# A change to a kernel

A Trainium2 kernel in raw Bass. Each change is traced through the code before it is run; then its result is given, and at the end why.

## The inputs

From the reference program:

~~~python
kernel_name = 'mk_gnn_resnorm_d4_gnn_r32_991eb0'
~~~

The reference program's inputs, by name, type and shape:

~~~text
x: float32 [3125, 64]
src: int32 [103125]
dst: int32 [103125]
edge_attr_10: float32 [103125, 10]
edge_attr_64: float32 [103125, 64]
node_vec: float32 [3125]
L0_gnn_W_curv: float32 [64, 1]
L0_gnn_b_curv: float32 [64]
L0_gnn_W_lin: float32 [64, 64]
L0_gnn_b_lin: float32 [64]
L1_gnn_u: float32 [128, 64]
L1_gnn_W1: float32 [192, 64]
L1_gnn_b1: float32 [64]
L1_gnn_W2: float32 [64, 64]
L1_gnn_b2: float32 [64]
L2_gnn_conv_wl: float32 [5, 64, 128]
L2_gnn_conv_bl: float32 [5, 64]
L2_gnn_conv_wr: float32 [5, 64, 64]
L2_gnn_ln_g: float32 [5, 64]
L2_gnn_ln_b: float32 [5, 64]
L2_gnn_adapter_w: float32 [64, 64]
L2_gnn_adapter_b: float32 [64]
L2_gnn_mlp_w1: float32 [256, 64]
L2_gnn_mlp_b1: float32 [256]
L2_gnn_mlp_ln_g: float32 [256]
L2_gnn_mlp_ln_b: float32 [256]
L2_gnn_mlp_w2: float32 [64, 256]
L2_gnn_mlp_b2: float32 [64]
L3_gnn_W_edge: float32 [10, 64]
L3_gnn_b_edge: float32 [64]
L3_gnn_W1: float32 [64, 64]
L3_gnn_b1: float32 [64]
L3_gnn_W2: float32 [64, 64]
L3_gnn_b2: float32 [64]
L3_gnn_bn_gamma: float32 [64]
L3_gnn_bn_beta: float32 [64]
~~~

## The kernel

This version passes the check below. Parts that the changes do not touch are left out, as marked.

~~~python
from contextlib import ExitStack
import concourse.bass as bass
from concourse import mybir
F32 = mybir.dt.float32
BF16 = mybir.dt.bfloat16
I32 = mybir.dt.int32
ALU = mybir.AluOpType
ACT = mybir.ActivationFunctionType
AX = mybir.AxisListType.X
P = 128
D = 64
N = 3125
NB = 125
NA = N // NB
E = 103125
TC = 27
NCH = 30
T = TC * NCH
EP = P * T
W1 = TC + 1
# ... lines 21 to 23 left out
GR = 3
NG = TC // GR
# ... lines 26 to 32 left out
def bc(ap, shape):
    return ap.to_broadcast(list(shape))
class Chain:
    def __init__(self, eng, sem, base=0):
        self.eng, self.sem, self.base, self.n = eng, sem, base, 0
    def __call__(self, ins):
        self.n += 1
        ins.then_inc(self.sem, 1)
        self.eng.wait_ge(self.sem, self.base + self.n)
def pieces(total, step):
    return [(i, min(step, total - i)) for i in range(0, total, step)]
class Linear:
# ... lines 45 to 52 left out
    def pe(self, pe, nc, ps_turn, ps_out, held_tiles, ident, L=0):
        i = 0
        for src in self.sources:
            k = src.shape[2]
            for a0, n in pieces(NA, TG):
# ... lines 58 to 60 left out
                for j in range(n):
                    ins = nc.tensor.transpose(ps_turn[0:k, i % 2, j * NB:(j + 1) * NB], src[:, a0 + j, :],
# ... lines 63 to 66 left out
        for i, (a0, n) in enumerate(self.groups):
            if i >= 2:
                pe.wait_ge(self.added, L * len(self.groups) + self.made0 + i - 1)
            for j in range(n):
                for s, (src, w) in enumerate(zip(self.sources, self.weights)):
                    k = src.shape[2]
                    ins = nc.tensor.matmul(ps_out[0:NB, i % 2, j * self.width:(j + 1) * self.width],
# ... lines 74 to 93 left out
class Norm:
    def __init__(self, shared, stat, repeats=1):
        self.var_ready, self.root_ready = shared["sems"]
        self.start, self.stat = shared["count"], stat
        shared["count"] += repeats
    def dve(self, dve, nc, link, y, scratch, L=0):
# ... lines 100 to 114 left out
    LINKS = 7
# ... lines 116 to 137 left out
class Carry:
    LINKS = 2
# ... lines 140 to 144 left out
    def pe(self, pe, nc, ps_carry, tails, carry_t, carry, carry_from, ident, tails_sem, tails_value, L):
# ... lines 146 to 150 left out
        for i, (a0, n) in enumerate(pieces(NA, TG)):
            if i >= 2:
                pe.wait_ge(self.taken, L * (self.reads * NGT) + self.reads * (i - 1))
            for j in range(n):
                ins = nc.tensor.matmul(ps_carry[0:NB, i % 2, j * P:(j + 1) * P], carry_from[:, a0 + j, :], carry[:],
                                       start=True, stop=True)
            ins.then_inc(self.brought, 1)
    def dve(self, dve, nc, link, ps_carry, tails_t, carry_t, carry, carry_mask, agg, no_carry, L):
# ... lines 159 to 167 left out
        for i, (a0, n) in enumerate(pieces(NA, TG)):
            dve.wait_ge(self.brought, L * NGT + i + 1)
            got = ps_carry[0:NB, i % 2, 0:n * P].rearrange("p (a f) -> p a f", f=P)
            at = slice(a0, a0 + n)
# ... lines 172 to 179 left out
def program(nc, t, out):
    top = ExitStack()
    def sem(name):
        return top.enter_context(nc.semaphore(name))
    def tiles(ctx, stage):
        def sb(name, shape, dt=F32):
            return ctx.enter_context(nc.sbuf_tensor(f"{stage}_{name}", list(shape), dt))
        def ps(name, shape, dt=F32):
            return ctx.enter_context(nc.psum_tensor(f"{stage}_{name}", list(shape), dt))
# ... lines 189 to 196 left out
    with top:
        sb, _ = tiles(top, "all")
        sb_top = sb
        ident = sb("ident", [P, P])
        later = sb("later", [P, P])
# ... lines 202 to 208 stand in the diff
        carry_from = sb("carry_from", [P, NA, NB])
        no_carry = sb("no_carry", [NB, NA])
        end_row = sb("end_row", [NB, NA], I32)
        has_in = sb("has_in", [NB, NA])
        in_share = sb("in_share", [NB, NA])
        out_share = sb("out_share", [NB, NA])
        h = sb("h", [NB, NA, D])
        stat = sb("stat", [NB, 4, NA])
# ... lines 217 to 220 left out
        with ExitStack() as ctx:
            sb, ps = tiles(ctx, "prep")
# ... lines 223 to 234 stand in the diff
            prev_f = sb("prev_f", [P, 1])
# ... lines 236 to 249 stand in the diff
            first_row = sb("first_row", [NB, NA], I32)
            xc = sb("xc", [NB, NA, D + 1])
# ... lines 252 to 268 stand in the diff
            zeros_stored, head_got, head_put, cont_made, cont_rows = (
                sem(n) for n in ("zeros_stored", "head_got", "head_put", "cont_made", "cont_rows"))
            FZ = T * (D + 1) // 15
            first_flat = first_rows[0:EP, :].rearrange("(p t) d -> p (t d)", t=T)
            assert FZ <= 2 * TROWS and T * (D + 1) % 30 == 0
# ... lines 274 to 280 stand in the diff
                    sp.dma_start(curv[:], t["node_vec"].rearrange("(b a) -> b a", a=NA)).then_inc(x_loaded, 16)
                    sp.dma_start(h[:].rearrange("b a d -> b (a d)"), nodes(t["x"])).then_inc(x_loaded, 16)
                    sp.wait_ge(const_done, 2)
                    sp.dma_start(prev_last[1:P, :], t["dst_pad"][0:P - 1, T - 1:T],
# ... lines 285 to 300 left out
                def _(pool):
                    nc.gpsimd.iota(grid[:], [[1, P]], base=0, channel_multiplier=-1).then_inc(iota_done, 1)
                    nc.gpsimd.iota(count_i[:], [[1, P]], base=0, channel_multiplier=0).then_inc(iota_done, 1)
                    nc.gpsimd.iota(lane_i[:], [[1, 1]], base=0, channel_multiplier=1).then_inc(iota_done, 1)
# ... lines 305 to 312 left out
                    pool.indirect_dma_start(head[:], None, xc_rows,
                                            bass.IndirectOffsetOnAxis(ap=ends_i[:, 1, 0:1], axis=0)).then_inc(head_got, 16)
# ... lines 315 to 322 stand in the diff
                def _(dve):
                    link = Chain(dve, chain)
# ... lines 325 to 336 left out
                    link(v.tensor_copy(curv_part[:, 0, :], curv[:]))
                    link(v.tensor_tensor(curv_rest[:], curv[:], curv_part[:, 0, :], ALU.subtract))
# ... lines 339 to 351 stand in the diff
                    link(v.tensor_copy(keep[:, :, 1:W1], work2[:].rearrange("p (c t) -> p c t", t=TC)))
                    link(v.tensor_scalar(keep_big[:], keep[:], 2.0, -1.0, ALU.mult, ALU.add))
                    link(v.tensor_scalar(keep_big[:], keep_big[:], BIG, None, ALU.mult))
# ... lines 355 to 357 left out
                    link(v.tensor_tensor(spans[:], dst_f[:, 0:1], dst_f[:, T - 1:T], ALU.is_equal))
                    v.tensor_tensor(cont[:], cont[:], spans[:], ALU.mult).then_inc(cont_made, 1)
                    dve.wait_ge(cont_rows, 1)
# ... lines 361 to 403 stand in the diff
                    link(v.tensor_scalar(nwork[:, 0, :], end_f[:], 1.0 / T, 0.5 / T - 0.5, ALU.mult, ALU.add))
                    link(v.tensor_scalar(nwork[:, 0, :], nwork[:, 0, :], ROUND, ROUND, ALU.add, ALU.subtract))
                    link(v.tensor_scalar(nwork[:, 1, :], nwork[:, 0, :], float(T), None, ALU.mult))
# ... lines 407 to 410 left out
                    v.tensor_scalar(nwork[:, 2, :], nwork[:, 2, :], 1.0, None, ALU.subtract).then_inc(keys, 1)
                    for i, (a0, n) in enumerate(pieces(NA, TG)):
                        dve.wait_ge(keyed, i + 1)
                        v.tensor_scalar(carry_from[:, a0:a0 + n, :],
                                        ps_misc[:, i % 2, 0:n * NB].rearrange("p (a b) -> p a b", b=NB),
                                        lane[:], None, ALU.is_equal).then_inc(key_used, 1)
# ... lines 417 to 459 stand in the diff
                                     start=True, stop=True).then_inc(offsets, 1)
                    pe.wait_ge(keys, 1)
                    for i, (a0, n) in enumerate(pieces(NA, TG)):
                        if i >= 2:
                            pe.wait_ge(key_used, i - 1)
                        for j in range(n):
                            ins = nc.tensor.matmul(ps_misc[:, i % 2, j * NB:(j + 1) * NB],
# ... lines 467 to 481 stand in the diff
            filled = sb("filled", [P, 2, TC, CF])
            fill_in = sb("fill_in", [P, CF * W1])
            fill_keep = sb("fill_keep", [P, CF * W1], BF16)
            fill_out = sb("fill_out", [P, CF * W1])
            w_curv = sb("w_curv", [P, D])
            b_curv = sb("b_curv", [P, D])
# ... lines 488 to 499 stand in the diff
            in3, keep3, out3 = (a[:].rearrange("p (f t) -> p f t", t=W1) for a in (fill_in, fill_keep, fill_out))
            fill_loaded = [sem(f"fill_loaded{k}") for k in range(2)]
            edge_loaded = [sem(f"edge_loaded{k}") for k in range(2)]
            curv_loaded, fill_turned, fill_masked, fill_scanned = (
                sem(n) for n in ("curv_loaded", "fill_turned", "fill_masked", "fill_scanned"))
            wchain, arg_ready, gate_ready, rows_made = (sem(n) for n in ("wchain", "arg_ready", "gate_ready", "rows_made"))
# ... lines 506 to 511 stand in the diff
                def _(sp):
                    sp.dma_start(w_curv[:], bc(t["w_curv"], [P, D])).then_inc(curv_loaded, 16)
                    sp.dma_start(b_curv[:], bc(t["b_curv"], [P, D])).then_inc(curv_loaded, 16)
                    sp.wait_ge(curv_loaded, 32)
                    sp.sem_inc(fill_turned, 2)
                    sp.sem_inc(same_free, 2)
                    first_by_part = first_rows[0:EP, :].rearrange("(p t) d -> p t d", t=T)
                    edge_by_part = t["edge64"].rearrange("(p t) d -> p t d", t=T)
                    with sp.Fori(0, NCH // 2) as g:
                        for k in range(2):
                            sp.wait_ge(fill_turned, g * 2 + (k + 1))
                            sp.dma_start(filled[:, k, :, :], first_by_part[:, bass.ds((g * 2 + k) * TC, TC), :]
                                         ).then_inc(fill_loaded[k], 16)
                            sp.wait_ge(same_free, g * 2 + (k + 1))
                            sp.dma_start(rows[:, k, :, D:2 * D], edge_by_part[:, bass.ds((g * 2 + k) * TC, TC), :]
# ... lines 527 to 553 stand in the diff
                    link = Chain(dve, wchain)
                    dve.wait_ge(curv_loaded, 32)
                    dve.sem_inc(fill_scanned, 1)
# ... lines 557 to 578 stand in the diff
                            dve.wait_ge(sent[k], g + 1)
                            v.tensor_tensor(to_row[:, k, :], src_f[:, bass.ds(c * TC, TC)], diff[:],
                                            ALU.subtract).then_inc(index_ready, 1)
                            dve.wait_ge(fill_masked, c + 1)
                            dve.wait_ge(fill_turned, c + 3)
                            link(v.tensor_copy(in3[:, :, 0:1], out3[:, :, TC:W1]))
                            v.tensor_tensor_scan(fill_out[:], fill_keep[:], fill_in[:], 0.0, ALU.mult,
# ... lines 586 to 592 stand in the diff
                                            bc(w_curv[:].unsqueeze(2), [P, D, TC]), ALU.mult).then_inc(rows_made, 1)
                            dve.wait_ge(rows_made, c * 2 + 1)
                            v.tensor_tensor(gate[:], gate[:], bc(b_curv[:].unsqueeze(2), [P, D, TC]),
                                            ALU.add).then_inc(arg_ready, 1)
                            dve.wait_ge(gate_ready, c + 1)
                            v.tensor_tensor(rows[:, k, :, 0:D].rearrange("p t f -> p f t"), gate[:], out3[:, 0:D, 1:W1],
# ... lines 599 to 631 stand in the diff
                        for k in range(2):
                            c = g * 2 + k
                            pool.wait_ge(index_ready, c + 1)
                            for i in range(TC):
                                if i % GR == 0:
                                    pool.wait_ge(sums_held, c * NG + (i // GR + 1))
                                pool.wait_ge(table_done[i % NT], c * (16 * TC // NT) + 16 * (i // NT + 1))
                                pool.sem_inc(pool_stepped, 1)
                                pool.indirect_dma_start(
                                    tables[i % NT], bass.IndirectOffsetOnAxis(ap=to_row[:, k, i:i + 1], axis=0),
                                    sums[:, k, i, :], None, compute_op=ALU.add).then_inc(table_done[i % NT], 16)
# ... lines 643 to 648 left out
        with ExitStack() as ctx:
            sb, ps = tiles(ctx, "nodes01")
# ... lines 651 to 673 left out
            with nc.Block() as block:
                @block.sync
                def _(sp):
# ... lines 677 to 690 left out
                def _(dve):
# ... lines 692 to 723 left out
                def _(act):
                    lin0.act(act, nc, ps_turn, held)
                    act.wait_ge(gelu_in, 1)
                    nc.scalar.activation(y2[:], y[:], ACT.Gelu).then_inc(gelu_out, 1)
                    norm0.act(act, nc)
                    lin1.act(act, nc, ps_turn, held)
                    lin2.act(act, nc, ps_turn, held)
                    norm1.act(act, nc)
                    adapt.act(act, nc, ps_turn, held)
                @block.tensor
                def _(pe):
# ... lines 735 to 745 left out
        with ExitStack() as ctx:
            sb, ps = tiles(ctx, "sage")
# ... lines 748 to 766 left out
            with nc.Block() as block:
                @block.vector
                def _(dve):
                    nc.vector.memset(run_max[:], 0.0).then_inc(sage_zeroed, 1)
                    nc.vector.memset(run_sum[:], 0.0).then_inc(sage_zeroed, 1)
                    dve.wait_ge(sage_zeroed, 2)
                @block.sync
                def _(sp):
                    for k in range(2):
                        sp.sem_inc(pass2.used[k], 1)
# ... lines 777 to 784 left out
                    both = sb("both", [P, TC, 2 * D])
# ... lines 786 to 789 left out
                        def _(sp):
                            sp.dma_start(w_agg[:], t["w_agg"][bass.ds(L * (2 * D), 2 * D), :]).then_inc(layer_loaded, 16)
                            sp.dma_start(w_self[:], t["w_self"][bass.ds(L * D, D), :]).then_inc(layer_loaded, 16)
                            sp.dma_start(vecs[:], bc(t["conv_vecs"][bass.ds(L, 1), :, :], [NB, 3, D])).then_inc(layer_loaded, 16)
                            pass2.load_indices(sp, t["src_pad"], index, L)
                            sp.wait_ge(layer_loaded, L * 48 + 48)
                            sp.sem_inc(pass2.sp_done, 1)
# ... lines 797 to 857 left out
                        def _(sp):
                            sp.wait_ge(silu_out, L * 2 + 2)
                            sp.dma_start(nodes(h_rows[0:N, :]), hl[:].rearrange("b a d -> b (a d)")).then_inc(h_put2, 16)
                            sp.wait_ge(h_put2, L * 16 + 16)
                            sp.sem_inc(pass2.sp_done, 1)
# ... lines 863 to 883 left out
                        def _(act):
                            conv.act(act, nc, ps_turn, held, L)
                            norm.act(act, nc, L)
                            act.wait_ge(silu_in, L + 1)
                            nc.scalar.activation(hl[:], y[:], ACT.Silu).then_inc(silu_out, 1)
                            nc.scalar.activation(res[:], y[:], ACT.Silu).then_inc(silu_out, 1)
                        @block.tensor
                        def _(pe):
                            fix.pe(pe, nc, ps_carry, tails, carry_t, carry, carry_from, ident, nodechain,
                                   L * (2 + Carry.LINKS + Norm.LINKS + 3) + 2, L)
                            pe.wait_ge(agg_ready, L * 2 + 2)
                            conv.pe(pe, nc, ps_turn, ps_out, held, ident, L)
# ... lines 896 to 917 left out
                def _(sp):
                    sp.dma_start(w_in[:], t["w_mlp1"]).then_inc(mlp_loaded, 16)
                    sp.dma_start(w_out[:], t["w_mlp2"].rearrange("(s k) f -> k s f", s=2)).then_inc(mlp_loaded, 16)
                    sp.dma_start(b_in[:], bc(t["mlp_vecs"].unsqueeze(0), [NB, 3, HID])).then_inc(mlp_loaded, 16)
                    sp.dma_start(b_out[:], bc(t["b_mlp2"], [NB, D])).then_inc(mlp_loaded, 16)
                    sp.wait_ge(x3_ready, 1)
                    sp.dma_start(nodes(h_rows[0:N, :]), h[:].rearrange("b a d -> b (a d)")).then_inc(x3_put, 16)
                    sp.wait_ge(x3_put, 16)
# ... lines 926 to 941 left out
                def _(act):
                    mlp1.act(act, nc, ps_turn, held)
                    act.wait_ge(msilu_in, 1)
                    nc.scalar.activation(z[:], z[:], ACT.Silu).then_inc(msilu_out, 1)
                    norm_h.act(act, nc)
                    mlp2.act(act, nc, ps_turn, held)
                    norm2.act(act, nc)
                @block.tensor
                def _(pe):
                    pe.wait_ge(mlp_loaded, 64)
                    mlp1.pe(pe, nc, ps_turn, ps_out, held, ident)
                    pe.wait_ge(z_ready, 1)
                    mlp2.pe(pe, nc, ps_turn, ps_out, held, ident)
        with ExitStack() as ctx:
            sb, ps = tiles(ctx, "last")
# ... lines 957 to 972 left out
                both = sb("both", [P, TC, D])
# ... lines 974 to 996 left out
                    def _(pool):
                        pass3.gather(pool, h_rows, index, got, 0)
                        pool.wait_ge(e_stored, 16 * NCH)
                        for a in range(NA):
                            pool.indirect_dma_start(agg[:, a, D:2 * D], None, sum_rows,
                                                    bass.IndirectOffsetOnAxis(ap=end_row[:, a:a + 1], axis=0)
                                                    ).then_inc(e_ends, 16)
                        pool.wait_ge(e_ends, 16 * NA)
# ... lines 1005 to 1080 left out
                    def _(sp):
                        sp.dma_start(w1[:], t["w_last1"]).then_inc(f_loaded, 16)
                        sp.dma_start(w2[:], t["w_last2"]).then_inc(f_loaded, 16)
                        sp.dma_start(vec[:], bc(t["last_vecs"].unsqueeze(0), [NB, 4, D])).then_inc(f_loaded, 16)
                        sp.wait_ge(f_done, 1)
                        sp.dma_start(nodes(out), h[:].rearrange("b a d -> b (a d)")).then_inc(f_put, 16)
                        sp.wait_ge(f_put, 16)
# ... lines 1088 to 1117 left out
                    def _(act):
                        l1.act(act, nc, ps_turn, held)
                        l2.act(act, nc, ps_turn, held)
                        act.wait_ge(f_root, 1)
                        nc.scalar.activation(bn[:, 2, :], bn[:, 1, :], ACT.Sqrt).then_inc(f_root_out, 1)
                        norm3.act(act, nc)
# ... lines 1124 to 1173 left out
~~~

## The check

Each version is built for the chip and then run in the instruction-level simulator with its race detector on. The run must end, and the outputs must be finite and agree with the reference within bounds. A version can fail by a data race, a semaphore race, a deadlock, NaN or inf, wrong values, a read of memory that it has not written, or a refusal by the build. The simulator fills memory that was never written with NaN and refuses most reads of bytes that still belong to an earlier tile.

## Change 1, to the kernel above

~~~diff
--- before.py
+++ after.py
@@ -202,7 +202,12 @@
         earlier = sb("earlier", [P, P])
         lane = sb("lane", [P, 1])
         src_f = sb("src_f", [P, T])
-        curv_src = sb("curv_src", [P, T])
+        src_hi = sb("src_hi", [P, T], BF16)
+        src_lo = sb("src_lo", [P, T], BF16)
+        count_h = sb("count_h", [P, NB], BF16)
+        ident_h = sb("ident_h", [P, P], BF16)
+        zero_h = sb("zero_h", [P, P], BF16)
+        curv_part = sb("curv_part", [NB, 3, NA], BF16)
         keep = sb("keep", [P, NCH, W1])
         keep_big = sb("keep_big", [P, NCH, W1])
         carry_mask = sb("carry_mask", [P, P])
@@ -223,12 +228,10 @@
             grid = sb("grid", [P, P], I32)
             count_i = sb("count_i", [P, P], I32)
             lane_i = sb("lane_i", [P, 1], I32)
-            count_h = sb("count_h", [P, NB], BF16)
-            ident_h = sb("ident_h", [P, P], BF16)
             ends_i = sb("ends_i", [P, 2, T], I32)
             dst_f = sb("dst_f", [P, T])
-            hi = sb("hi", [P, 2, T], BF16)
-            lo = sb("lo", [P, 2, T], BF16)
+            dst_hi = sb("dst_hi", [P, T], BF16)
+            dst_lo = sb("dst_lo", [P, T], BF16)
             work = sb("work", [P, T])
             work2 = sb("work2", [P, T])
             prev_last = sb("prev_last", [P, 1], I32)
@@ -236,14 +239,11 @@
             cont = sb("cont", [P, 1])
             spans = sb("spans", [P, 1])
             curv = sb("curv", [NB, NA])
-            curv_part = sb("curv_part", [NB, 3, NA], BF16)
             curv_rest = sb("curv_rest", [NB, NA])
             hot_hi = sb("hot_hi", [P, 2, TC, NB], BF16)
             hot_lo = sb("hot_lo", [P, 2, TC, NA], BF16)
-            turned_hot = sb("turned_hot", [NB, 2, GR, P], BF16)
-            picked = sb("picked", [P, TC, NA])
-            deg = sb("deg", [NB, 2, NA])
-            run = sb("run", [NB, 2, NA])
+            deg = sb("deg", [NB, NA])
+            run = sb("run", [NB, NA])
             start_f = sb("start_f", [NB, NA])
             end_f = sb("end_f", [NB, NA])
             nwork = sb("nwork", [NB, 4, NA])
@@ -252,17 +252,13 @@
             x0 = sb("x0", [NB, NA, D])
             zero = sb("zero", [P, TROWS])
             head = sb("head", [P, D + 1])
-            zero_h = sb("zero_h", [P, P], BF16)
-            ps_deg = ps("ps_deg", [P, 2, 512])
-            ps_hot = ps("ps_hot", [P, 2, 1024], BF16)
-            ps_pick = ps("ps_pick", [P, 2, 512])
+            ps_deg = ps("ps_deg", [P, 512])
             ps_misc = ps("ps_misc", [P, 2, 512])
             loaded, x_loaded, prev_loaded = sem("loaded"), sem("x_loaded"), sem("prev_loaded")
             iota_done, const_done, zeroed = sem("iota_done"), sem("const_done"), sem("zeroed")
             chain, digits = sem("prep_chain"), sem("digits")
-            hot_ready = sem("hot_ready")
-            hot_used = sem("hot_used")
-            hot_turned, hot_held, looked, pick_used = (sem(n) for n in ("hot_turned", "hot_held", "looked", "pick_used"))
+            hot_ready = sem("dst_hot_ready")
+            hot_used = sem("dst_hot_used")
             deg_made, totals, offsets, keys, keyed, key_used = (
                 sem(n) for n in ("deg_made", "totals", "offsets", "keys", "keyed", "key_used"))
             first_ready, xc_ready, xc_stored, placed = (sem(n) for n in ("first_ready", "xc_ready", "xc_stored", "placed"))
@@ -274,7 +270,7 @@
             with nc.Block() as block:
                 @block.sync
                 def _(sp):
-                    sp.sem_inc(hot_used, 1)
+                    sp.sem_inc(hot_used, 2)
                     sp.dma_start(ends_i[:, 0, :], t["src_pad"]).then_inc(loaded, 16)
                     sp.dma_start(ends_i[:, 1, :], t["dst_pad"]).then_inc(loaded, 16)
                     sp.dma_start(x0[:].rearrange("b a d -> b (a d)"), nodes(t["x"])).then_inc(x_loaded, 16)
@@ -315,8 +311,6 @@
                     pool.wait_ge(first_ready, 1)
                     pool.wait_ge(zeros_stored, 16 * 31)
                     for a in range(NA):
-                        if a:
-                            pool.wait_ge(placed, 16 * a)
                         pool.indirect_dma_start(first_rows, bass.IndirectOffsetOnAxis(ap=first_row[:, a:a + 1], axis=0),
                                                 xc[:, a, :], None).then_inc(placed, 16)
                 @block.vector
@@ -339,13 +333,13 @@
                     link(v.tensor_copy(curv_part[:, 1, :], curv_rest[:]))
                     link(v.tensor_tensor(curv_part[:, 2, :], curv_rest[:], curv_part[:, 1, :], ALU.subtract))
                     dve.wait_ge(loaded, 32)
-                    for i, full in enumerate((src_f, dst_f)):
+                    for i, full, hi, lo in ((0, src_f, src_hi, src_lo), (1, dst_f, dst_hi, dst_lo)):
                         link(v.tensor_copy(full[:], ends_i[:, i, :]))
                         link(v.tensor_scalar(work[:], full[:], 1.0 / NA, 0.5 / NA - 0.5, ALU.mult, ALU.add))
                         link(v.tensor_scalar(work[:], work[:], ROUND, ROUND, ALU.add, ALU.subtract))
-                        link(v.tensor_copy(hi[:, i, :], work[:]))
+                        link(v.tensor_copy(hi[:], work[:]))
                         link(v.tensor_scalar(work[:], work[:], -float(NA), None, ALU.mult))
-                        link(v.tensor_tensor(lo[:, i, :], work[:], full[:], ALU.add))
+                        link(v.tensor_tensor(lo[:], work[:], full[:], ALU.add))
                     link(v.memset(work2[:, 0:1], 0.0))
                     link(v.tensor_tensor(work2[:, 1:T], dst_f[:, 1:T], dst_f[:, 0:T - 1], ALU.is_equal))
                     link(v.memset(keep[:, :, 0:1], 0.0))
@@ -361,43 +355,31 @@
                     link(v.tensor_copy(carry_mask[:], ps_misc[:, 0, 0:P]))
                     link(v.tensor_scalar(carry_mask[0:D, :], carry_mask[0:D, :], 2.0, -1.0, ALU.mult, ALU.add))
                     link(v.tensor_scalar(carry_mask[0:D, :], carry_mask[0:D, :], BIG, None, ALU.mult))
-                    base = link.n
-                    with dve.Fori(0, NCH) as c:
-                        dve.wait_ge(hot_used, c + 1)
-                        for i in range(2):
-                            v.tensor_tensor(hot_hi[:, i, :, :], bc(count_h[:].unsqueeze(1), [P, TC, NB]),
-                                            bc(hi[:, i, bass.ds(c * TC, TC)].unsqueeze(2), [P, TC, NB]),
+                    with dve.Fori(0, NCH // 2) as g:
+                        for k in range(2):
+                            dve.wait_ge(hot_used, g * 2 + (k + 1))
+                            v.tensor_tensor(hot_hi[:, k, :, :], bc(count_h[:].unsqueeze(1), [P, TC, NB]),
+                                            bc(dst_hi[:, bass.ds((g * 2 + k) * TC, TC)].unsqueeze(2), [P, TC, NB]),
                                             ALU.is_equal).then_inc(hot_ready, 1)
-                            v.tensor_tensor(hot_lo[:, i, :, :], bc(count_h[:, 0:NA].unsqueeze(1), [P, TC, NA]),
-                                            bc(lo[:, i, bass.ds(c * TC, TC)].unsqueeze(2), [P, TC, NA]),
+                            v.tensor_tensor(hot_lo[:, k, :, :], bc(count_h[:, 0:NA].unsqueeze(1), [P, TC, NA]),
+                                            bc(dst_lo[:, bass.ds((g * 2 + k) * TC, TC)].unsqueeze(2), [P, TC, NA]),
                                             ALU.is_equal).then_inc(hot_ready, 1)
-                        dve.wait_ge(hot_ready, c * 4 + 4)
-                        for g in range(NG):
-                            dve.wait_ge(looked, c * NG + g + 1)
-                            v.tensor_tensor(picked[:, g * GR:(g + 1) * GR, :],
-                                            ps_pick[:, g % 2, 0:GR * NA].rearrange("p (t a) -> p t a", a=NA),
-                                            hot_lo[:, 0, g * GR:(g + 1) * GR, :], ALU.mult).then_inc(pick_used, 1)
-                        dve.wait_ge(pick_used, c * NG + NG)
-                        v.tensor_reduce(curv_src[:, bass.ds(c * TC, TC)], picked[:], AX, ALU.add).then_inc(chain, 1)
-                        dve.wait_ge(chain, c + base + 1)
-                    link.n += NCH
                     dve.wait_ge(deg_made, 1)
-                    link(v.tensor_copy(deg[:], ps_deg[0:NB, :, 0:NA]))
+                    link(v.tensor_copy(deg[:], ps_deg[0:NB, 0:NA]))
                     link(v.memset(nwork[:, 3, :], 1.0))
-                    link(v.tensor_tensor_scan(run[:, 1, :], nwork[:, 3, :], deg[:, 1, :], 0.0, ALU.mult, ALU.add))
-                    v.tensor_copy(nwork[:, 0, 0:1], run[:, 1, NA - 1:NA]).then_inc(totals, 1)
+                    link(v.tensor_tensor_scan(run[:], nwork[:, 3, :], deg[:], 0.0, ALU.mult, ALU.add))
+                    v.tensor_copy(nwork[:, 0, 0:1], run[:, NA - 1:NA]).then_inc(totals, 1)
                     dve.wait_ge(offsets, 1)
-                    link(v.tensor_tensor(end_f[:], run[:, 1, :], bc(ps_misc[0:NB, 1, 0:1], [NB, NA]), ALU.add))
-                    link(v.tensor_tensor(start_f[:], end_f[:], deg[:, 1, :], ALU.subtract))
-                    link(v.tensor_scalar(has_in[:], deg[:, 1, :], 1.0, None, ALU.min))
+                    link(v.tensor_tensor(end_f[:], run[:], bc(ps_misc[0:NB, 1, 0:1], [NB, NA]), ALU.add))
+                    link(v.tensor_tensor(start_f[:], end_f[:], deg[:], ALU.subtract))
+                    link(v.tensor_scalar(has_in[:], deg[:], 1.0, None, ALU.min))
                     link(v.tensor_scalar(nwork[:, 1, :], start_f[:], float(EP), None, ALU.subtract))
                     link(v.tensor_scalar(nwork[:, 1, :], nwork[:, 1, :], lane[0:NB, :], None, ALU.subtract))
                     link(v.tensor_tensor(nwork[:, 1, :], nwork[:, 1, :], has_in[:], ALU.mult))
                     link(v.tensor_scalar(nwork[:, 1, :], nwork[:, 1, :], lane[0:NB, :], float(EP), ALU.add, ALU.add))
                     v.tensor_copy(first_row[:], nwork[:, 1, :]).then_inc(first_ready, 1)
-                    for i, share in ((1, in_share), (0, out_share)):
-                        link(v.tensor_scalar(nwork[:, 2, :], deg[:, i, :], 1.0, None, ALU.max))
-                        link(v.reciprocal(share[:], nwork[:, 2, :]))
+                    link(v.tensor_scalar(nwork[:, 2, :], deg[:], 1.0, None, ALU.max))
+                    link(v.reciprocal(in_share[:], nwork[:, 2, :]))
                     link(v.tensor_tensor(in_share[:], in_share[:], has_in[:], ALU.mult))
                     link(v.tensor_scalar(end_f[:], end_f[:], 1.0, 0.0, ALU.subtract, ALU.max))
                     link(v.tensor_copy(end_row[:], end_f[:]))
@@ -417,43 +399,19 @@
                 @block.tensor
                 def _(pe):
                     pe.wait_ge(chain, 1)
-                    for i in range(2):
-                        nc.tensor.matmul(ps_deg[0:NB, i, 0:NA], zero_h[:, 0:NB], zero_h[:, 0:NA],
-                                         start=True, stop=False, skip_group_check=True)
+                    nc.tensor.matmul(ps_deg[0:NB, 0:NA], zero_h[:, 0:NB], zero_h[:, 0:NA], start=True, stop=False,
+                                     skip_group_check=True)
                     pe.wait_ge(cont_made, 1)
                     nc.tensor.matmul(ps_misc[:, 0, 0:P], bc(cont[:], [P, P]), ident[:],
                                      start=True, stop=True).then_inc(cont_rows, 1)
-                    with pe.Fori(0, NCH) as c:
-                        pe.wait_ge(hot_ready, c * 4 + 4)
-                        for g in range(NG):
-                            if g >= 2:
-                                pe.wait_ge(hot_held, c * NG + g - 1)
-                            for j in range(GR):
-                                ins = nc.tensor.transpose(ps_hot[0:NB, g % 2, j * P:(j + 1) * P],
-                                                          hot_hi[:, 0, g * GR + j, :], ident_h[:])
-                            ins.then_inc(hot_turned, 1)
-                            for i in range(2):
-                                for j in range(GR):
-                                    nc.tensor.matmul(ps_deg[0:NB, i, 0:NA], hot_hi[:, i, g * GR + j, :],
-                                                     hot_lo[:, i, g * GR + j, :], start=False, stop=False,
-                                                     skip_group_check=True)
-                            pe.wait_ge(hot_held, c * NG + g + 1)
-                            if g >= 2:
-                                pe.wait_ge(pick_used, c * NG + g - 1)
-                            for j in range(GR):
-                                for s in range(3):
-                                    ins = nc.tensor.matmul(ps_pick[:, g % 2, j * NA:(j + 1) * NA],
-                                                           turned_hot[:, g % 2, j, :], curv_part[:, s, :],
-                                                           start=(s == 0), stop=(s == 2))
-                            if g < NG - 1:
-                                ins.then_inc(looked, 1)
-                        ins.then_inc(looked, 1)
-                        pe.wait_ge(looked, c * NG + NG)
-                        pe.wait_ge(pick_used, c * NG + NG)
-                        pe.sem_inc(hot_used, 1)
-                    nc.tensor.matmul(ps_deg[0:NB, 1, 0:NA], zero_h[:, 0:NB], zero_h[:, 0:NA],
-                                     start=False, stop=True, skip_group_check=True)
-                    nc.tensor.matmul(ps_deg[0:NB, 0, 0:NA], zero_h[:, 0:NB], zero_h[:, 0:NA],
+                    with pe.Fori(0, NCH // 2) as g:
+                        for k in range(2):
+                            pe.wait_ge(hot_ready, g * 4 + (2 * k + 2))
+                            for j in range(TC):
+                                ins = nc.tensor.matmul(ps_deg[0:NB, 0:NA], hot_hi[:, k, j, :], hot_lo[:, k, j, :],
+                                                       start=False, stop=False, skip_group_check=True)
+                            ins.then_inc(hot_used, 1)
+                    nc.tensor.matmul(ps_deg[0:NB, 0:NA], zero_h[:, 0:NB], zero_h[:, 0:NA],
                                      start=False, stop=True, skip_group_check=True).then_inc(deg_made, 1)
                     pe.wait_ge(totals, 1)
                     nc.tensor.matmul(ps_misc[0:NB, 1, 0:1], later[0:NB, 0:NB], nwork[:, 0, 0:1],
@@ -467,15 +425,6 @@
                                                    bc(nwork[:, 2, a0 + j:a0 + j + 1], [NB, P]), ident[0:NB, 0:NB],
                                                    start=True, stop=True)
                         ins.then_inc(keyed, 1)
-                @block.scalar
-                def _(act):
-                    with act.Fori(0, NCH) as c:
-                        for g in range(NG):
-                            act.wait_ge(hot_turned, c * NG + g + 1)
-                            if g >= 2:
-                                act.wait_ge(looked, c * NG + g - 1)
-                            nc.scalar.activation(turned_hot[:, g % 2, :, :].rearrange("p t e -> p (t e)"),
-                                                 ps_hot[0:NB, g % 2, 0:GR * P], ACT.Copy).then_inc(hot_held, 1)
         with ExitStack() as ctx:
             sb, ps = tiles(ctx, "scatter")
             CF = D + 1
@@ -488,12 +437,20 @@
             diff = sb("diff", [P, TC])
             gate = sb("gate", [P, D, TC])
             rows = sb("rows", [P, 2, TC, 2 * D])
-            same = sb("same", [P, TC, P])
-            before = sb("before", [P, GR, P])
+            same = sb("same", [P, 2, TC, P])
+            before = sb("before", [P, TC, P], BF16)
+            hot_hi = sb("hot_hi", [P, TC, NB], BF16)
+            hot_lo = sb("hot_lo", [P, TC, NA], BF16)
+            turned_hot = sb("turned_hot", [NB, 2, GR, P], BF16)
+            picked = sb("picked", [P, TC, NA])
+            curv_src = sb("curv_src", [P, TC])
             dup = sb("dup", [P, TC])
             spare = sb("spare", [P, 1])
             to_row = sb("to_row", [P, 2, TC], I32)
-            src_now = sb("src_now", [P, TC])
+            src_now = sb("src_now", [P, 2, TC])
+            ps_deg = ps("ps_deg", [P, 512])
+            ps_hot = ps("ps_hot", [P, 1024], BF16)
+            ps_pick = ps("ps_pick", [P, 2, 512])
             sums = sb("sums", [P, 2, TC, 2 * D])
             ps_src = ps("ps_src", [P, 2, 512])
             ps_sum = ps("ps_sum", [P, 2, 512])
@@ -506,6 +463,8 @@
             src_rows, same_made, summed, sums_held, same_free = (
                 sem(n) for n in ("src_rows", "same_made", "summed", "sums_held", "same_free"))
             index_ready, src_copied = sem("index_ready"), sem("src_copied")
+            hot_ready, hot_turned, hot_held, looked, pick_used, deg_made = (
+                sem("src_" + n) for n in ("hot_ready", "hot_turned", "hot_held", "looked", "pick_used", "deg_made"))
             sent = [sem(f"sent{k}") for k in range(2)]
             with nc.Block() as block:
                 @block.sync
@@ -527,27 +486,44 @@
                                          ).then_inc(edge_loaded[k], 16)
                 @block.scalar
                 def _(act):
-                    with act.Fori(0, NCH // 2) as g:
+                    def copy_sources(c, k):
+                        act.wait_ge(same_free, c + 1)
+                        nc.scalar.activation(src_now[:, k, :], src_f[:, bass.ds(c * TC, TC)],
+                                             ACT.Copy).then_inc(src_copied, 1)
+                    def hold_hot(c, j):
+                        act.wait_ge(hot_turned, c * NG + (j + 1))
+                        if j >= 2:
+                            act.wait_ge(looked, c * NG + (j - 1))
+                        nc.scalar.activation(turned_hot[:, j % 2, :, :].rearrange("p t e -> p (t e)"),
+                                             ps_hot[0:NB, 0:GR * P], ACT.Copy).then_inc(hot_held, 1)
+                    def chunk(g, k, last=False):
+                        c = g * 2 + k
+                        act.wait_ge(fill_scanned, c + 1)
+                        nc.scalar.activation(keep3, bc(keep[:, bass.ds(c, 1), :], [P, CF, W1]),
+                                             ACT.Copy).then_inc(fill_masked, 1)
+                        act.wait_ge(fill_loaded[k], g * 16 + 16)
+                        nc.scalar.activation(in3[:, :, 1:W1], filled[:, k, :, :].rearrange("p t f -> p f t"),
+                                             ACT.Copy).then_inc(fill_turned, 1)
+                        act.wait_ge(arg_ready, c + 1)
+                        nc.scalar.activation(gate[:], gate[:], ACT.Sigmoid).then_inc(gate_ready, 1)
+                        if not last:
+                            copy_sources(c + 1, 1 - k)
+                        for j in range(NG):
+                            act.wait_ge(summed, c * NG + (j + 1))
+                            if j == 0:
+                                act.wait_ge(sent[k], g + 1)
+                            nc.scalar.activation(sums[:, k, j * GR:(j + 1) * GR, :].rearrange("p t f -> p (t f)"),
+                                                 ps_sum[:, j % 2, 0:GR * P], ACT.Copy).then_inc(sums_held, 1)
+                            if not last:
+                                hold_hot(c + 1, j)
+                    copy_sources(0, 0)
+                    for j in range(NG):
+                        hold_hot(0, j)
+                    with act.Fori(0, NCH // 2 - 1) as g:
                         for k in range(2):
-                            c = g * 2 + k
-                            act.wait_ge(fill_scanned, c + 1)
-                            nc.scalar.activation(keep3, bc(keep[:, bass.ds(c, 1), :], [P, CF, W1]),
-                                                 ACT.Copy).then_inc(fill_masked, 1)
-                            act.wait_ge(same_free, c + 2)
-                            nc.scalar.activation(src_now[:], src_f[:, bass.ds(c * TC, TC)],
-                                                 ACT.Copy).then_inc(src_copied, 1)
-                            act.wait_ge(fill_loaded[k], g * 16 + 16)
-                            nc.scalar.activation(in3[:, :, 1:W1], filled[:, k, :, :].rearrange("p t f -> p f t"),
-                                                 ACT.Copy).then_inc(fill_turned, 1)
-                            act.wait_ge(arg_ready, c + 1)
-                            nc.scalar.activation(gate[:], gate[:], ACT.Sigmoid).then_inc(gate_ready, 1)
-                            for j in range(NG):
-                                act.wait_ge(summed, c * NG + (j + 1))
-                                if j == 0:
-                                    act.wait_ge(sent[k], g + 1)
-                                nc.scalar.activation(
-                                    sums[:, k, j * GR:(j + 1) * GR, :].rearrange("p t f -> p (t f)"),
-                                    ps_sum[:, j % 2, 0:GR * P], ACT.Copy).then_inc(sums_held, 1)
+                            chunk(g, k)
+                    chunk(NCH // 2 - 1, 0)
+                    chunk(NCH // 2 - 1, 1, last=True)
                 @block.vector
                 def _(dve):
                     v = nc.vector
@@ -557,22 +533,36 @@
                     dve.sem_inc(sent[0], 1)
                     link(v.tensor_scalar(spare[:], lane[:], float(N + 1), None, ALU.add))
                     link(v.memset(fill_out[:], 0.0))
-                    base, per = link.n, 2 * NG + 5
+                    base, per = link.n, 7
                     with dve.Fori(0, NCH // 2) as g:
                         for k in range(2):
                             c = g * 2 + k
                             link = Chain(dve, wchain, c * per + base)
-                            dve.wait_ge(same_free, c + 2)
+                            v.tensor_tensor(hot_hi[:], bc(count_h[:].unsqueeze(1), [P, TC, NB]),
+                                            bc(src_hi[:, bass.ds(c * TC, TC)].unsqueeze(2), [P, TC, NB]),
+                                            ALU.is_equal).then_inc(hot_ready, 1)
+                            v.tensor_tensor(hot_lo[:], bc(count_h[:, 0:NA].unsqueeze(1), [P, TC, NA]),
+                                            bc(src_lo[:, bass.ds(c * TC, TC)].unsqueeze(2), [P, TC, NA]),
+                                            ALU.is_equal).then_inc(hot_ready, 1)
                             for j in range(NG):
                                 at = slice(j * GR, (j + 1) * GR)
                                 dve.wait_ge(src_rows, c * NG + (j + 1))
-                                v.tensor_tensor(same[:, at, :], ps_src[:, j % 2, 0:GR * P].rearrange("p (t e) -> p t e", e=P),
+                                v.tensor_tensor(same[:, k, at, :],
+                                                ps_src[:, j % 2, 0:GR * P].rearrange("p (t e) -> p t e", e=P),
                                                 bc(src_f[:, bass.ds(c * TC + j * GR, GR)].unsqueeze(2), [P, GR, P]),
                                                 ALU.is_equal).then_inc(same_made, 1)
+                                dve.wait_ge(looked, c * NG + (j + 1))
+                                v.tensor_tensor(picked[:, at, :],
+                                                ps_pick[:, j % 2, 0:GR * NA].rearrange("p (t a) -> p t a", a=NA),
+                                                hot_lo[:, at, :], ALU.mult).then_inc(pick_used, 1)
                                 dve.wait_ge(same_made, c * NG + (j + 1))
-                                link(v.tensor_tensor(before[:], same[:, at, :], bc(earlier[:].unsqueeze(1), [P, GR, P]),
-                                                     ALU.mult))
-                                link(v.tensor_reduce(dup[:, at], before[:], AX, ALU.add))
+                                for i in range(j * GR, (j + 1) * GR):
+                                    ins = v.tensor_tensor_reduce(out=before[:, i, :], in0=same[:, k, i, :], in1=earlier[:],
+                                                                 scale=1.0, scalar=0.0, op0=ALU.mult, op1=ALU.add,
+                                                                 accum_out=dup[:, i:i + 1])
+                            link(ins)
+                            dve.wait_ge(pick_used, c * NG + NG)
+                            link(v.tensor_reduce(curv_src[:], picked[:], AX, ALU.add))
                             link(v.tensor_scalar(dup[:], dup[:], 1.0, None, ALU.min))
                             link(v.scalar_tensor_tensor(out=diff[:], in0=src_f[:, bass.ds(c * TC, TC)], scalar=spare[:, 0:1],
                                                         in1=dup[:], op0=ALU.subtract, op1=ALU.mult))
@@ -586,7 +576,7 @@
                                                  ALU.add).then_inc(fill_scanned, 1)
                             dve.wait_ge(fill_scanned, c + 2)
                             dve.wait_ge(index_ready, c + 1)
-                            link(v.tensor_tensor(diff[:], curv_src[:, bass.ds(c * TC, TC)], out3[:, D, 1:W1], ALU.subtract))
+                            link(v.tensor_tensor(diff[:], curv_src[:], out3[:, D, 1:W1], ALU.subtract))
                             link(v.scalar_tensor_tensor(out=diff[:], in0=diff[:], scalar=-1.0, in1=diff[:], op0=ALU.mult,
                                                         op1=ALU.max))
                             v.tensor_tensor(gate[:], bc(diff[:].unsqueeze(1), [P, D, TC]),
@@ -599,33 +589,68 @@
                                             ALU.mult).then_inc(rows_made, 1)
                             dve.wait_ge(rows_made, c * 2 + 2)
                             assert link.n == per, link.n
+                    dve.wait_ge(deg_made, 1)
+                    link = Chain(dve, wchain, NCH * per + base)
+                    link(v.tensor_scalar(stat[:, 0, :], ps_deg[0:NB, 0:NA], 1.0, None, ALU.max))
+                    link(v.reciprocal(out_share[:], stat[:, 0, :]))
                 @block.tensor
                 def _(pe):
-                    with pe.Fori(0, NCH // 2) as g:
+                    def prepare(c, k, j):
+                        if j >= 2:
+                            pe.wait_ge(same_made, c * NG + (j - 1))
+                        for i in range(j * GR, (j + 1) * GR):
+                            ins = nc.tensor.matmul(ps_src[:, j % 2, (i % GR) * P:(i % GR + 1) * P],
+                                                   bc(src_now[:, k, i:i + 1], [P, P]), ident[:], start=True, stop=True)
+                        ins.then_inc(src_rows, 1)
+                        for i in range(GR):
+                            ins = nc.tensor.transpose(ps_hot[0:NB, i * P:(i + 1) * P], hot_hi[:, j * GR + i, :],
+                                                      ident_h[:])
+                        ins.then_inc(hot_turned, 1)
+                        for i in range(j * GR, (j + 1) * GR):
+                            nc.tensor.matmul(ps_deg[0:NB, 0:NA], hot_hi[:, i, :], hot_lo[:, i, :], start=False,
+                                             stop=False, skip_group_check=True)
+                        if j >= 2:
+                            pe.wait_ge(pick_used, c * NG + (j - 1))
+                        pe.wait_ge(hot_held, c * NG + (j + 1))
+                        for i in range(GR):
+                            for s in range(3):
+                                ins = nc.tensor.matmul(ps_pick[:, j % 2, i * NA:(i + 1) * NA],
+                                                       turned_hot[:, j % 2, i, :], curv_part[:, s, :],
+                                                       start=(s == 0), stop=(s == 2))
+                        ins.then_inc(looked, 1)
+                    def add_up(c, k, j):
+                        if j >= 2:
+                            pe.wait_ge(sums_held, c * NG + (j - 1))
+                        for i in range(j * GR, (j + 1) * GR):
+                            ins = nc.tensor.matmul(ps_sum[:, j % 2, (i % GR) * P:(i % GR + 1) * P], same[:, k, i, :],
+                                                   rows[:, k, i, :], start=True, stop=True)
+                        ins.then_inc(summed, 1)
+                    def chunk(g, k, last=False):
+                        c = g * 2 + k
+                        pe.wait_ge(rows_made, c * 2 + 2)
+                        pe.wait_ge(edge_loaded[k], g * 16 + 16)
+                        if not last:
+                            pe.wait_ge(hot_ready, c * 2 + 4)
+                            pe.wait_ge(src_copied, c + 2)
+                        for j in range(NG):
+                            add_up(c, k, j)
+                            if not last:
+                                prepare(c + 1, 1 - k, j)
+                        pe.wait_ge(sums_held, c * NG + NG)
+                        pe.sem_inc(same_free, 1)
+                    nc.tensor.matmul(ps_deg[0:NB, 0:NA], zero_h[:, 0:NB], zero_h[:, 0:NA], start=True, stop=False,
+                                     skip_group_check=True)
+                    pe.wait_ge(hot_ready, 2)
+                    pe.wait_ge(src_copied, 1)
+                    for j in range(NG):
+                        prepare(0, 0, j)
+                    with pe.Fori(0, NCH // 2 - 1) as g:
                         for k in range(2):
-                            c = g * 2 + k
-                            pe.wait_ge(src_copied, c + 1)
-                            for j in range(NG):
-                                if j >= 2:
-                                    pe.wait_ge(same_made, c * NG + (j - 1))
-                                for i in range(GR):
-                                    ins = nc.tensor.matmul(
-                                        ps_src[:, j % 2, i * P:(i + 1) * P],
-                                        bc(src_now[:, j * GR + i:j * GR + i + 1], [P, P]), ident[:], start=True, stop=True)
-                                ins.then_inc(src_rows, 1)
-                            pe.wait_ge(rows_made, c * 2 + 2)
-                            pe.wait_ge(same_made, c * NG + NG)
-                            pe.wait_ge(edge_loaded[k], g * 16 + 16)
-                            for j in range(NG):
-                                if j >= 2:
-                                    pe.wait_ge(sums_held, c * NG + (j - 1))
-                                for i in range(GR):
-                                    ins = nc.tensor.matmul(ps_sum[:, j % 2, i * P:(i + 1) * P],
-                                                           same[:, j * GR + i, :], rows[:, k, j * GR + i, :],
-                                                           start=True, stop=True)
-                                ins.then_inc(summed, 1)
-                            pe.wait_ge(sums_held, c * NG + NG)
-                            pe.sem_inc(same_free, 1)
+                            chunk(g, k)
+                    chunk(NCH // 2 - 1, 0)
+                    chunk(NCH // 2 - 1, 1, last=True)
+                    nc.tensor.matmul(ps_deg[0:NB, 0:NA], zero_h[:, 0:NB], zero_h[:, 0:NA], start=False, stop=True,
+                                     skip_group_check=True).then_inc(deg_made, 1)
                 @block.gpsimd
                 def _(pool):
                     with pool.Fori(0, NCH // 2) as g:
~~~

### Trace

1. Hunks in order.
 - Top tiles: `curv_src` leaves; `src_hi`, `src_lo`, `count_h`, `ident_h`, `zero_h`, `curv_part` arrive.
 - Prep tiles: `dst_hi`/`dst_lo` replace `hi`/`lo`; `turned_hot`, `picked`, `ps_hot`, `ps_pick` go; `deg`, `run`, `ps_deg` lose an axis; two semaphores are renamed.
 - Prep sync: `hot_used` starts at 2.
 - Prep gpsimd: the `placed` wait between scatters into `first_rows` goes.
 - Prep vector and tensor: the loop counts destinations only; the scalar block goes.
 - Scatter tiles: `same` and `src_now` doubled; `before` becomes BF16; source hot tiles and three PSUM tiles and six semaphores are added.
 - Scatter scalar, vector, tensor: the lookup for chunk c+1 is pipelined with the sums of chunk c; the out-degree is read at the end.

2. Space. Scatter PSUM: `ps_deg` 1 bank, `ps_hot` 1024 BF16 = 2 KiB = 1, `ps_pick` 2, `ps_src` 2, `ps_sum` 2, which makes 8 of 8. SBUF: the three 27648-byte tiles `rows`, `same`, `sums` give 82944, and the other printed scatter tiles about 60 KB. The printed top tiles take about 36 KB. About 178 KB against 208 KiB is far from the limit; lines 217 to 220 are left out.

3. Prep loop. `hot_used` is 2; c=0 needs 1, c=1 needs 2, c=2 needs 3, which requires chunk 0's matmuls. So `hot_hi[:, k]` is rewritten only after its reader. PE waits `g * 4 + (2 * k + 2)`: 2, 4, ..., and 60 at g=14, k=1, against 60 increments. `zero_h` is in the top scope, so its later scatter read is of the bytes prep wrote. `ps_deg` starts with `start=True` over 125 partitions, that is, all four quadrants, and closes with `deg_made`.

4. Prep scatter. Removed: `pool.wait_ge(placed, 16 * a)`. Now 25 indirect DMAs writing `first_rows` are in flight together. Are their rows distinct? `first_row` is `(start - EP - lane) * has_in + lane + EP`. With `has_in` 1 it is `start`, distinct per node. With `has_in` 0 it is `EP + b`, the same for every a in lane b. Two nodes without incoming edges in one lane write one row by two DMAs. Also the address is data-dependent, and each DMA names the whole of `first_rows` as its destination. The Trainium skill's DMA page states that two DMAs through the same engine are not ordered and that only the completion semaphore orders them. No line remaining between two trips waits. Whether real inputs contain such nodes is not printed; E = 33 × 3125 makes them unlikely. Values would not suffer, since row `EP + b` is a spare row. The question stays open as an ordering matter.

5. Vector link count in scatter. Links per chunk: last `tensor_tensor_reduce` 1, `curv_src` 2, `dup` min 3, `diff` 4, `in3` copy 5, `diff` 6, absolute value 7. `per = 7` agrees, and the assert holds. After the loop the chain resumes at `NCH * per + base`. The 27 reduces write different `dup` columns on the in-order vector queue; `link(ins)` waits on the last before `dup` is read. `before` holds only 0 or 1, exact in BF16, and the accumulator output `dup` is F32.

6. `same[:, k]` and `rows[:, k]` lost the vector wait `same_free, c + 2`. Chunk 2 writes `same[:, 0]` after `src_rows >= 19`, which PE posts in `prepare(2, 0, 0)` inside its chunk 1. Its chunk 0, the reader of that half, precedes in PE order and matmuls complete in order, as the tensor engine page says. `rows` is written later still. The PE reader of `same` for chunk c waits `rows_made, c * 2 + 2`, which follows all `same_made` waits.

7. `src_now`. `copy_sources(2, 0)` waits `same_free >= 3`: 2 plus chunk 0. The previous reader of half 0 was `prepare(0, 0, ...)`, before chunk 0. PE reads it after `src_copied, c + 2`.

8. `hot_hi` and `hot_lo` are single. Vector rewrites them in chunk c+1 after waiting `looked` up to `c * NG + 9`; that increment is on the last pick matmul, after every transpose and degree matmul of the chunk. `picked` reads `hot_lo` after `looked`, which itself follows PE's `hot_ready` wait.

9. PSUM turns. `prepare` j=2 waits `same_made` 1 and `pick_used` 1, freeing bank 0. At the next chunk j=0 reuses bank 0, last held by j=8; PE's `hot_ready, c * 2 + 4` comes after vector waited on both last increments. `ps_hot` has one bank: transposes of j+1 follow `hot_held, j + 1` in PE order. `turned_hot` half j%2 is rewritten after `looked` j-1. `add_up` waits `sums_held`, and the chunk end waits all nine.

10. Deadlock? First trips: vector makes hots 0 without waiting; scalar copies sources 0; PE runs `prepare(0, 0, 0)`, scalar `hold_hot`, vector `same`, `picked`, then on to `arg_ready`. In chunk c scalar gives `gate_ready`, `src_copied` c+2, then for each j waits `summed` and holds hot c+1. PE alternates `add_up` and `prepare` in the same order. Vector has left chunk c by then, so hots c+1 and `same_made` follow. Last: `chunk(14, 1, last=True)` skips preparation, PE closes `deg_made`, vector waits for it. Totals: `looked` 270, `hot_ready` 60, `src_copied` 30. No cycle.

11. `out_share` is now made from `ps_deg` in scatter through `stat[:, 0, :]`, written there before being read. The source pad with `src_hi` outside 0..124 would only give an all-zero row. Semaphore names carry `src_` or `dst_`, and none of the printed ones repeats.

12. Forecast. Every pipelined buffer closes by a printed wait. The one ordering removed with nothing in its place is step 4: 25 unordered scatters into one DRAM tensor, with a shared spare row per lane by construction. If the detector takes the indirect destination as the whole tensor, or two nodes lack in-edges, the race is met in prep, before anything else. If it goes by actual rows and all nodes have in-edges, the version passes. A data race on `first_rows` is judged somewhat more likely.

Verdict before the run: it fails with a data race (chance of passing: 45 in 100).

### Result

The version passed the check.

## Why change 1 passed

A near version failed with a data race:

~~~text
PsumBankConflict: PSUM bank conflict (core 0): PE WRITE(scatter_ps_pick) and the earlier DVE READ(scatter_ps_pick) both use PSUM bank 2, partitions 0-31, and nothing orders them: the earlier instruction is DVE instruction #136 and engine PE is only synchronized with DVE instructions through #134.
Prior Instruction I-903 : DVE TensorTensor wait:S[src_looked]>=R[DVE_tmp_894] out=[dt.float32@scatter_picked_set:[[675, 128], [1, 75]]] in=[dt.float32@scatter_ps_pick_set:[[512, 128], [1, 75]], dt.bfloat16@scatter_hot_lo_set:[[675, 128], [1, 75]]] op=AluOpType.mult  update:S[src_pick_used]++1
[cut]
~~~

From that version to this one:

~~~diff
--- before.py
+++ after.py
@@ -450,6 +450,6 @@
             src_now = sb("src_now", [P, 2, TC])
             ps_deg = ps("ps_deg", [P, 512])
-            ps_hot = ps("ps_hot", [P, 2, 512], BF16)
-            ps_pick = ps("ps_pick", [P, 2, 256])
+            ps_hot = ps("ps_hot", [P, 1024], BF16)
+            ps_pick = ps("ps_pick", [P, 2, 512])
             sums = sb("sums", [P, 2, TC, 2 * D])
             ps_src = ps("ps_src", [P, 2, 512])
@@ -496,5 +496,5 @@
                             act.wait_ge(looked, c * NG + (j - 1))
                         nc.scalar.activation(turned_hot[:, j % 2, :, :].rearrange("p t e -> p (t e)"),
-                                             ps_hot[0:NB, j % 2, 0:GR * P], ACT.Copy).then_inc(hot_held, 1)
+                                             ps_hot[0:NB, 0:GR * P], ACT.Copy).then_inc(hot_held, 1)
                     def chunk(g, k, last=False):
                         c = g * 2 + k
@@ -603,8 +603,6 @@
                                                    bc(src_now[:, k, i:i + 1], [P, P]), ident[:], start=True, stop=True)
                         ins.then_inc(src_rows, 1)
-                        if j >= 2:
-                            pe.wait_ge(hot_held, c * NG + (j - 1))
                         for i in range(GR):
-                            ins = nc.tensor.transpose(ps_hot[0:NB, j % 2, i * P:(i + 1) * P], hot_hi[:, j * GR + i, :],
+                            ins = nc.tensor.transpose(ps_hot[0:NB, i * P:(i + 1) * P], hot_hi[:, j * GR + i, :],
                                                       ident_h[:])
                         ins.then_inc(hot_turned, 1)
~~~

The place most likely to break is the pick buffer in `prepare`. Its two halves are written by PE and read by the vector engine's `picked` multiply, and the wait `pe.wait_ge(pick_used, c * NG + (j - 1))` lets PE reuse half `j % 2` while the other half may still be being read. That is sound only if the halves are different banks.

Here `ps("ps_pick", [P, 2, 512])` is F32, so each half is 2048 bytes, one whole bank. In the near version, `[P, 2, 256]` puts both halves into one 2 KiB bank. PE's write of one half then met the vector read of the other: the message names `scatter_ps_pick`, bank 2, and PE synchronized with DVE only through #134 while the read is #136. The rule, that two engines on one bank and quadrant collide even at disjoint columns, is the Trainium skill's PSUM page; the message likewise judges by bank and partitions.

The bank for this was free: `ps_hot` takes 2048 bytes, one bank, in both versions, so the near version used 1+1+1+2+2, which is 7, and now 1+1+2+2+2 is 8. With `ps_hot` a single buffer, the transposes of j+1 follow `pe.wait_ge(hot_held, c * NG + (j + 1))` in PE order, so the dropped `hot_held` wait is not needed.

The trace in hindsight. Steps 4 and 12 went wrong. Step 4 left the removal of `pool.wait_ge(placed, 16 * a)` open as an ordering matter, and step 12 judged a race there the more likely outcome, supposing without a basis that the detector treats the indirect destination as the whole of `first_rows`, or that nodes without in-edges occur. The run passed, so it reported no race there; how the detector treats the indirect destination, and whether any node lacks in-edges, was not run separately. Step 4 had itself shown that rows with in-edges are distinct (`start`), that shared rows `EP + b` are spare, and that E = 33 × 3125 makes such nodes unlikely. The printed code thus favoured a pass, though it does not state the detector's granularity. The chip's lack of order between DMAs is real, but matters only where rows coincide.

Steps 2 and 9 did reach the decisive places: one bank per `ps_pick` half, and `hot_held` before the next transposes. Step 9 did not say that bank-sized halves are what makes the `pick_used` wait enough.

To carry over. When a PSUM double buffer is added, compute the bytes of each half: for halves that share a quadrant, a wait that frees only the older half is enough only if the halves lie in different 2 KiB banks. For indirect scatters whose waits are dropped, ask whether rows can coincide before calling a race.
